# A change to a kernel

A Trainium2 kernel in Tile for eight cores. Each change is traced through the code before it is run; then its result is given, and at the end why.

## The inputs

From the reference program:

~~~python
kernel_name = 'mk_cond_seq_d1_seqx_r4_a1ac83'
~~~

The reference program's inputs, by name, type and shape, before any split over the cores:

~~~text
x: bfloat16 [8, 512, 256]
cond_1024: bfloat16 [8, 256]
L0_cond_ln1_w: bfloat16 [256]
L0_cond_ln1_b: bfloat16 [256]
L0_cond_ln2_w: bfloat16 [256]
L0_cond_ln2_b: bfloat16 [256]
L0_cond_wq: bfloat16 [256, 256]
L0_cond_bq: bfloat16 [256]
L0_cond_wk: bfloat16 [256, 256]
L0_cond_bk: bfloat16 [256]
L0_cond_wv: bfloat16 [256, 256]
L0_cond_bv: bfloat16 [256]
L0_cond_wo: bfloat16 [256, 256]
L0_cond_bo: bfloat16 [256]
L0_cond_wt_attn: bfloat16 [256, 512]
L0_cond_bt_attn: bfloat16 [512]
L0_cond_wt_ffn: bfloat16 [256, 512]
L0_cond_bt_ffn: bfloat16 [512]
L0_cond_w1: bfloat16 [256, 1024]
L0_cond_b1: bfloat16 [1024]
L0_cond_w2: bfloat16 [1024, 256]
L0_cond_b2: bfloat16 [256]
~~~

## The kernel

This version passes the check below.

~~~python
import numpy as np
from contextlib import ExitStack
from concourse import bass, mybir, masks
from concourse.libnrt import PhysicalAddress, logical_to_physical_core_id
from concourse.kernels.custom_comms.operand import get_peer_info
DT = mybir.dt
BF = DT.bfloat16
F32 = DT.float32
AF = mybir.ActivationFunctionType
OP = mybir.AluOpType
AX = mybir.AxisListType
ET = mybir.EngineType
P = "L0_cond_"
EPS = 1e-5
def input_shard_spec():
    return {
        "x": (("core_a", "core_b", "hbm"), None, None),
        "cond_1024": (("core_a", "core_b", "hbm"), None),
    }
def chip_cores(arm):
    base = arm.logical - arm.logical % 8
    return arm.logical % 8, [
        PhysicalAddress.from_phys(logical_to_physical_core_id(base + r, arm.node_id_4), node_id=arm.node_id_4)
        for r in range(8)
    ]
def kernel(tc, ins, outs):
    nc = tc.nc
    out = outs[0]
    W = {k[len(P):]: v for k, v in ins.items() if k.startswith(P)}
    with ExitStack() as es:
        const = es.enter_context(tc.sbuf_pool(name="const", bufs=1))
        work = es.enter_context(tc.sbuf_pool(name="work", bufs=2))
        ppool = es.enter_context(tc.sbuf_pool(name="ppool", bufs=10))
        pS = es.enter_context(tc.psum_pool(name="pS", bufs=2))
        pE = es.enter_context(tc.psum_pool(name="pE", bufs=3))
        pO = es.enter_context(tc.psum_pool(name="pO", bufs=1))
        every = const.tile([128, 8, 4, 256], BF, name="every")
        cc = es.enter_context(tc.collective(replica_groups=[list(range(8))], shared_outs=[every[:]], sems=3))
        def row(ap, n):
            return ap[:].rearrange("(a b) -> a b", b=n)
        def wide(nm, c, d):
            t = const.tile([128, c, d], BF, name="w_" + nm)
            return t, W[nm][:, :].rearrange("(c p) d -> p c d", p=128)
        x = const.tile([128, 4, 256], BF, name="x")
        rows = const.tile([10, 128], BF, name="rows")
        rows2 = const.tile([18, 128], BF, name="rows2")
        qkrows = const.tile([8, 128], BF, name="qkrows")
        brow = const.tile([1, 256], BF, name="brow")
        b2b = const.tile([128, 256], BF, name="b2b")
        rowoff = {}
        for base, lst in ((2, (("ln1_w", 2), ("ln1_b", 2), ("bt_attn", 4))),
                          (10, (("ln2_w", 2), ("ln2_b", 2), ("bt_ffn", 4), ("b1", 8), ("bv", 2)))):
            for nm, k in lst:
                rowoff[nm] = (base, k)
                base += k
        def load_row(eng, nm):
            o, k = rowoff[nm]
            t, o = (rows, o) if o < 10 else (rows2, o - 10)
            eng.dma_start(out=t[o:o + k, :], in_=row(W[nm], 128))
        def load_qk(eng, i, nm):
            eng.dma_start(
                out=qkrows[4 * i:4 * i + 4, :].rearrange("g (j e) -> g j e", e=32)[:, :, 1:17],
                in_=W[nm][:].rearrange("(g j e) -> g j e", g=4, e=16))
        wta, wta_d = wide("wt_attn", 2, 512)
        w_q, wq_d = wide("wq", 2, 256)
        w_k, wk_d = wide("wk", 2, 256)
        wv, wv_d = wide("wv", 2, 256)
        wo, wo_d = wide("wo", 2, 256)
        wtf, wtf_d = wide("wt_ffn", 2, 512)
        w1, w1_d = wide("w1", 2, 1024)
        w2, w2_d = wide("w2", 8, 256)
        dummy = const.tile([128, 512], BF, name="dummy")
        nc.vector.memset(dummy[:], 0.0)
        nc.vector.memset(qkrows[:], 0.0)
        epsc = const.tile([128, 1], F32, name="epsc")
        nc.vector.memset(epsc[:], EPS)
        xsrc = ins["x"][0, :, :].rearrange("(p t) d -> p t d", t=4)
        nc.sync.dma_start(out=x[:, 0:2, :], in_=xsrc[:, 0:2, :])
        nc.scalar.dma_start(out=x[:, 2:4, :], in_=xsrc[:, 2:4, :])
        load_row(nc.gpsimd, "ln1_w")
        load_row(nc.gpsimd, "ln1_b")
        nc.scalar.dma_start(out=rows[0:2, :], in_=ins["cond_1024"][0, :].rearrange("(a b) -> a b", b=128))
        load_row(nc.gpsimd, "bt_attn")
        nc.sync.dma_start(out=wta[:], in_=wta_d)
        nc.sync.dma_start(out=w_q[:], in_=wq_d)
        nc.sync.dma_start(out=w_k[:], in_=wk_d)
        nc.scalar.preload_act_table_set("natural_log_exp_and_others")
        ident = const.tile([128, 128], BF, name="ident")
        masks.make_identity(nc, ident[:])
        load_qk(nc.gpsimd, 0, "bq")
        load_qk(nc.gpsimd, 1, "bk")
        wqp = const.tile([128, 2, 16, 32], BF, name="wqp")
        wkp = const.tile([128, 2, 16, 32], BF, name="wkp")
        nc.vector.memset(wqp[:], 0.0)
        nc.vector.memset(wkp[:], 0.0)
        ones = const.tile([1, 128], BF, name="ones")
        nc.vector.memset(ones[:], 1.0)
        kadd = const.tile([128, 4], F32, name="kadd")
        nc.gpsimd.memset(kadd[:], 0.0)
        for j in range(4):
            nc.gpsimd.memset(kadd[32 * j:32 * j + 1, :], 1.0)
        for c in range(2):
            nc.gpsimd.tensor_copy(wqp[:, c, :, 1:17], w_q[:, c, :].rearrange("p (h e) -> p h e", e=16))
        for c in range(2):
            nc.gpsimd.tensor_copy(wkp[:, c, :, 1:17], w_k[:, c, :].rearrange("p (h e) -> p h e", e=16))
        nms = []
        for i in range(4):
            t = const.tile([128, 4, 32], BF, name=f"nm{i}")
            nc.gpsimd.memset(t[:], 0.0)
            nms.append(t)
        vaug = const.tile([128, 4, 16, 17], BF, name="vaug")
        nc.gpsimd.memset(vaug[:, :, :, 16:17], 1.0)
        nc.sync.dma_start(out=wv[:], in_=wv_d)
        nc.sync.dma_start(out=wo[:], in_=wo_d)
        nc.sync.dma_start(out=wtf[:], in_=wtf_d)
        for nm in ("bv", "ln2_w", "ln2_b", "bt_ffn", "b1"):
            load_row(nc.sync, nm)
        nc.sync.dma_start(out=brow[:], in_=row(W["bo"], 256))
        nc.sync.dma_start(out=w1[:], in_=w1_d)
        nc.sync.dma_start(out=w2[:], in_=w2_d)
        nc.sync.dma_start(out=b2b[:], in_=W["b2"][:].partition_broadcast(128))
        vec = const.tile([128, 28], F32, name="vec")
        vecb = const.tile([128, 28], BF, name="vecb")
        qkb = const.tile([128, 8], F32, name="qkb")
        def col(nm):
            o, k = rowoff[nm]
            return vec[:, o:o + k]
        def modvec_pe(wt, nm):
            ps = pE.tile([128, 4], F32, name="ps_t" + nm, tag="E")
            for j in range(4):
                for c in range(2):
                    nc.tensor.matmul(ps[:, j:j + 1], wt[:, c, j * 128:(j + 1) * 128], vecb[:, c:c + 1], start=(c == 0), stop=(c == 1))
            return ps
        def modvec_dve(ps, btname, wname, bname, nm):
            u = const.tile([128, 4], F32, name="u" + nm)
            nc.vector.tensor_add(u[:], ps[:], col(btname))
            A = const.tile([128, 2], F32, name="A" + nm)
            B = const.tile([128, 2], F32, name="B" + nm)
            nc.vector.scalar_tensor_tensor(A[:], u[:, 2:4], 1.0, col(wname), op0=OP.add, op1=OP.mult)
            nc.vector.scalar_tensor_tensor(B[:], u[:, 2:4], 1.0, col(bname), op0=OP.add, op1=OP.mult)
            nc.vector.tensor_add(B[:], B[:], u[:, 0:2])
            return A, B
        es.enter_context(tc.manual_schedule(engines={ET.PE, ET.Activation, ET.DVE}))
        OM = pO.tile([128, 512], F32, name="OM")
        def warm(n):
            for _ in range(n):
                S = pS.tile([128, 2, 512], F32, name="S", tag="S")
                nc.tensor.matmul(S[:, 0, :], dummy[:, 0:128], dummy[:], start=True, stop=True)
        z = const.tile([128, 4, 256], BF, name="z")
        st = const.tile([128, 4, 6], F32, name="st1")
        mv = const.tile([128, 4, 2], F32, name="mv1")
        rs = const.tile([128, 4], F32, name="rs1")
        for t in range(4):
            nc.vector.bn_stats(st[:, t, :], x[:, t, :])
        for t in range(4):
            nc.vector.bn_aggr(mv[:, t, :], st[:, t, :])
        nc.scalar.activation(rs[:], mv[:, :, 1], AF.Ln, bias=epsc[:, 0:1])
        nc.scalar.activation(rs[:], rs[:], AF.Exp, scale=-0.5)
        warm(11)
        ps_r = pE.tile([128, 512], BF, name="ps_r", tag="E")
        nc.tensor.transpose(ps_r[:, 0:10], rows[:, :], ident[0:10, 0:10])
        nc.vector.tensor_copy(vecb[:, 0:10], ps_r[:, 0:10])
        nc.vector.tensor_copy(vec[:, 0:10], ps_r[:, 0:10])
        ps1 = modvec_pe(wta, "1")
        A1, B1 = modvec_dve(ps1, "bt_attn", "ln1_w", "ln1_b", "1")
        for t in range(4):
            nc.vector.tensor_scalar(z[:, t, :], x[:, t, :], mv[:, t, 0:1], rs[:, t:t + 1], op0=OP.subtract, op1=OP.mult)
        warm(10)
        ps_q = pE.tile([128, 512], BF, name="ps_q", tag="E")
        nc.tensor.transpose(ps_q[:, 0:8], qkrows[:, :], ident[0:8, 0:8])
        nc.vector.tensor_copy(qkb[:], ps_q[:, 0:8])
        nc.vector.tensor_add(qkb[:, 4:8], qkb[:, 4:8], kadd[:])
        xnT = const.tile([128, 2, 512], BF, name="xnT")
        zT = [pE.tile([128, 512], BF, name=f"zT{c}", tag="E") for c in range(2)]
        for t in range(4):
            for c in range(2):
                nc.tensor.transpose(zT[c][:, t * 128:(t + 1) * 128], z[:, t, c * 128:(c + 1) * 128], ident[:])
        nc.vector.tensor_scalar(xnT[:, 0, :], zT[0][:], A1[:, 0:1], B1[:, 0:1], op0=OP.mult, op1=OP.add)
        nc.scalar.activation(xnT[:, 1, :], zT[1][:], AF.Identity, bias=B1[:, 1:2], scale=A1[:, 1:2])
        qT = [const.tile([128, 512], BF, name=f"qT{i}") for i in range(4)]
        kT = [const.tile([128, 512], BF, name=f"kT{i}") for i in range(4)]
        def proj(which, hg, eng, t0=0, t1=4):
            wp, lst, off = (wqp, qT, 0) if which == "q" else (wkp, kT, 4)
            ts_ = slice(t0 * 128, t1 * 128)
            ps = pE.tile([128, 512], F32, name="ps_qk", tag="E")
            for c in range(2):
                nc.tensor.matmul(ps[:, ts_], wp[:, c, 4 * hg:4 * hg + 4, :].rearrange("p h e -> p (h e)"), xnT[:, c, ts_], start=(c == 0), stop=(c == 1))
            bias = qkb[:, off + hg:off + hg + 1]
            if eng == "v":
                nc.vector.tensor_scalar_add(lst[hg][:, ts_], ps[:, ts_], bias)
            else:
                nc.scalar.activation(lst[hg][:, ts_], ps[:, ts_], AF.Identity, bias=bias)
        def vproj(half):
            ps = pE.tile([128, 2, 256], F32, name="ps_v", tag="E")
            for i in range(2):
                kt = 2 * half + i
                for c in range(2):
                    nc.tensor.matmul(ps[:, i, :], xnT[:, c, kt * 128:(kt + 1) * 128], wv[:, c, :], start=(c == 0), stop=(c == 1))
            nc.scalar.copy(vaug[:, 2 * half:2 * half + 2, :, 0:16], ps[:].rearrange("p k (h e) -> p k h e", e=16))
        proj("q", 0, "v", 0, 1)
        proj("k", 0, "a")
        proj("q", 1, "v", 0, 1)
        proj("k", 1, "a")
        xb = const.tile([128, 4, 256], F32, name="xb")
        L = {}
        def late1():
            ps = pE.tile([128, 512], BF, name="ps_r2", tag="E")
            nc.tensor.transpose(ps[:, 0:18], rows2[:, :], ident[0:18, 0:18])
            nc.scalar.copy(vecb[:, 10:28], ps[:, 0:18])
            nc.scalar.copy(vec[:, 10:28], ps[:, 0:18])
        def late2():
            L["ps"] = modvec_pe(wtf, "2")
        def late3():
            L["AB2"] = modvec_dve(L["ps"], "bt_ffn", "ln2_w", "ln2_b", "2")
        def late4():
            ps = pE.tile([128, 256], F32, name="ps_bo", tag="E")
            o = rowoff["bv"][0]
            for c in range(2):
                nc.tensor.matmul(ps[:], vecb[:, o + c:o + c + 1].to_broadcast([128, 128]), wo[:, c, :], start=(c == 0), stop=False)
            nc.tensor.matmul(ps[:], ones[:, :], brow[:, :], start=False, stop=True)
            bob = const.tile([128, 256], F32, name="bob")
            nc.scalar.copy(bob[:], ps[:])
            for t in range(4):
                nc.gpsimd.tensor_add(xb[:, t, :], bob[:], x[:, t, :])
        x1 = const.tile([128, 4, 256], F32, name="x1")
        x1b = const.tile([128, 4, 256], F32, name="x1b")
        x2T = const.tile([128, 2, 512], BF, name="x2T")
        hT = const.tile([128, 8, 512], BF, name="hT")
        y = const.tile([128, 4, 256], BF, name="y")
        O = OM[:, 0:272].rearrange("p (h e) -> p h e", e=17)
        mT = OM[:, 272:400]
        Pb, Q2 = {}, {}
        def pair(p):
            u = p // 2
            hg = u % 4
            return u // 4, hg, 2 * ((p % 2) ^ (hg // 2))
        def s_pe(p):
            qt, hg, j0 = pair(p)
            S = pS.tile([128, 2, 512], F32, name="S", tag="S")
            for i in range(2):
                r = slice(32 * (j0 + i), 32 * (j0 + i) + 17)
                nc.tensor.matmul(S[:, i, :], qT[hg][r, qt * 128:(qt + 1) * 128], kT[hg][r, :], start=True, stop=True)
            return S
        def s_max(p, S):
            qt, hg, j0 = pair(p)
            nc.vector.tensor_reduce(nms[hg][:, j0:j0 + 2, 0], S[:], axis=AX.X, op=OP.max, negate=True)
        def shift(u):
            qt, hg = u // 4, u % 4
            nc.tensor.matmul(mT, nms[hg][:].rearrange("p j e -> p (j e)"), ident[:], start=True, stop=False)
            nc.tensor.matmul(mT, ident[:], qT[hg][:, qt * 128:(qt + 1) * 128], start=False, stop=True)
            q2 = work.tile([128, 128], BF, name="q2", bufs=4)
            nc.scalar.copy(q2[:], mT)
            Q2[u] = q2
        def scoresT(p):
            qt, hg, j0 = pair(p)
            Es = [pE.tile([128, 4, 128], F32, name="E", tag="E") for i in range(2)]
            for kt in range(4):
                for i in range(2):
                    r = slice(32 * (j0 + i), 32 * (j0 + i) + 17)
                    nc.tensor.matmul(Es[i][:, kt, :], kT[hg][r, kt * 128:(kt + 1) * 128], Q2[p // 2][r, :], start=True, stop=True)
            for i in range(2):
                Pt = ppool.tile([128, 4, 128], BF, name="Pt")
                nc.scalar.activation(Pt[:], Es[i][:], AF.Exp, scale=0.25)
                Pb[(p // 2, j0 + i)] = Pt
        def av(u):
            hg = u % 4
            for j in range(4):
                Pt = Pb[(u, j)]
                h = 4 * hg + j
                for kt in range(4):
                    nc.tensor.matmul(O[:, h, :], Pt[:, kt, :], vaug[:, kt, h, :], start=(kt == 0), stop=(kt == 3))
        T = {}
        def post(qt):
            qs = slice(qt * 128, (qt + 1) * 128)
            def s1():
                rec = work.tile([128, 16], F32, name="rec")
                nc.vector.reciprocal(rec[:], O[:, :, 16])
                on = work.tile([128, 16, 16], BF, name="on")
                nc.vector.tensor_mul(on[:], O[:, :, 0:16], rec[:].unsqueeze(2).to_broadcast([128, 16, 16]))
                T["on"] = on
            def s2():
                ps = pE.tile([128, 2, 128], BF, name="oT_ps", tag="E")
                onf = T["on"][:].rearrange("p h e -> p (h e)")
                for c in range(2):
                    nc.tensor.transpose(ps[:, c, :], onf[:, c * 128:(c + 1) * 128], ident[:])
                oT = work.tile([128, 2, 128], BF, name="oT")
                nc.vector.tensor_copy(oT[:], ps[:])
                T["oT"] = oT
            def s3():
                ps = pE.tile([128, 256], F32, name="w_ps", tag="E")
                for c in range(2):
                    nc.tensor.matmul(ps[:], T["oT"][:, c, :], wo[:, c, :], start=(c == 0), stop=(c == 1))
                nc.vector.tensor_add(x1[:, qt, :], ps[:], xb[:, qt, :])
                st2 = work.tile([128, 6], F32, name="st2")
                mv2 = work.tile([128, 2], F32, name="mv2")
                nc.vector.bn_stats(st2[:], x1[:, qt, :])
                nc.vector.bn_aggr(mv2[:], st2[:])
                rs2 = work.tile([128, 1], F32, name="rs2")
                nc.scalar.activation(rs2[:], mv2[:, 1:2], AF.Ln, bias=epsc[:, 0:1])
                nc.scalar.activation(rs2[:], rs2[:], AF.Exp, scale=-0.5)
                nc.gpsimd.tensor_add(x1b[:, qt, :], x1[:, qt, :], b2b[:])
                T["mv2"], T["rs2"] = mv2, rs2
            def s4():
                z2 = work.tile([128, 256], BF, name="z2")
                nc.vector.tensor_scalar(z2[:], x1[:, qt, :], T["mv2"][:, 0:1], T["rs2"][:, 0:1], op0=OP.subtract, op1=OP.mult)
                T["z2"] = z2
            def s5():
                A2, B2 = L["AB2"]
                ps = pE.tile([128, 2, 128], BF, name="zT2", tag="E")
                for c in range(2):
                    nc.tensor.transpose(ps[:, c, :], T["z2"][:, c * 128:(c + 1) * 128], ident[:])
                for c in range(2):
                    nc.vector.tensor_scalar(x2T[:, c, qs], ps[:, c, :], A2[:, c:c + 1], B2[:, c:c + 1], op0=OP.mult, op1=OP.add)
            return [s1, s2, s3, s4, s5]
        def ffn1(t0, t1, f):
            n = (t1 - t0) * 128
            ts_ = slice(t0 * 128, t1 * 128)
            ps = pE.tile([128, 512], F32, name="h_ps", tag="E")
            for c in range(2):
                nc.tensor.matmul(ps[:, 0:n], w1[:, c, f * 128:(f + 1) * 128], x2T[:, c, ts_], start=(c == 0), stop=(c == 1))
            o = rowoff["b1"][0] + f
            nc.scalar.activation(hT[:, f, ts_], ps[:, 0:n], AF.Gelu, bias=vec[:, o:o + 1])
        def ffn2(t):
            ps = pE.tile([128, 256], F32, name="y_ps", tag="E")
            for f in range(8):
                nc.tensor.matmul(ps[:], hT[:, f, t * 128:(t + 1) * 128], w2[:, f, :], start=(f == 0), stop=(f == 7))
            nc.vector.tensor_add(y[:, t, :], ps[:], x1b[:, t, :])
        outv = out[:, :, :].rearrange("r (p t) d -> p r t d", t=4)
        def ship(i, t0, t1):
            for arm in tc.SwitchCoreId([ET.Pool, ET.SP], n=128):
                rank, pas = chip_cores(arm)
                if rank == 0:
                    if i == 0:
                        cc.wait_entry_barrier(synchronizes=[])
                    nc.sync.dma_start(out=outv[:, 0, t0:t1, :], in_=y[:, t0:t1, :])
                    inc = sum(bin(get_peer_info(pas[r], arm.pa).peer_dma_mask).count("1") for r in range(1, 8))
                    cc.wait_inc(cc.sems[i], inc, acquire=[every[:, :, t0:t1, :]])
                    nc.sync.dma_start(out=outv[:, 1:8, t0:t1, :], in_=every[:, 1:8, t0:t1, :])
                else:
                    p = get_peer_info(arm.pa, pas[0])
                    cc.remote_dma(every[:, rank, t0:t1, :], y[:, t0:t1, :], remote_sem=cc.sems[i],
                                  pid=p.peer_pid, routing_id=p.peer_routing_id, dma_engine_mask=p.peer_dma_mask)
        plan = {}
        def at(t, fn, *a):
            plan.setdefault(t, []).append((fn, a))
        LAG = 4
        NP = 32
        at(1, proj, "k", 2, "a")
        at(2, proj, "q", 2, "a", 0, 1)
        at(3, proj, "k", 3, "a")
        at(4, proj, "q", 3, "a", 0, 1)
        at(5, vproj, 0)
        at(6, vproj, 1)
        at(7, proj, "q", 0, "a", 1, 4)
        at(8, late1)
        at(9, proj, "q", 1, "a", 1, 4)
        at(10, late2)
        at(11, proj, "q", 2, "a", 1, 4)
        at(12, late3)
        at(12, late4)
        at(13, proj, "q", 3, "a", 1, 4)
        for u in range(16):
            at(2 * u + 7, av, u)
        for qt in range(3):
            b = 8 * qt + 6 + 7
            for k, fn in enumerate(post(qt)):
                at(b + 1 + k, fn)
        b = 8 + 6 + 7 + 6
        G = b
        for f in range(8):
            at(b, ffn1, 0, 2, f)
        at(b + 1, ffn2, 0)
        at(b + 2, ffn2, 1)
        at(b + 2, ship, 0, 0, 2)
        for p in range(NP + LAG):
            if p < NP:
                S = s_pe(p)
            if p >= LAG:
                scoresT(p - LAG)
            if p < NP:
                s_max(p, S)
            if p % 2 == 1 and p >= 3 and p // 2 - 1 < 16:
                shift(p // 2 - 1)
            for fn, a in plan.pop(p, []):
                fn(*a)
        for t in sorted(plan):
            for fn, a in plan[t]:
                fn(*a)
        for fn in post(3):
            fn()
        for f in range(8):
            ffn1(2, 3, f)
        for f in range(8):
            ffn1(3, 4, f)
        ffn2(2)
        ship(1, 2, 3)
        ffn2(3)
        ship(2, 3, 4)
~~~

## The check

Each version is built for the chip and then run in the instruction-level simulator with its race detector on. The run must end, and the outputs must be finite and agree with the reference within bounds. A version can fail by a data race, a semaphore race, a deadlock, NaN or inf, wrong values, a read of memory that it has not written, or a refusal by the build. The simulator fills memory that was never written with NaN and refuses most reads of bytes that still belong to an earlier tile. Tile gives a tile its slot at its first write; tiles of one tag take their slots in the order in which the code first writes them, while other ready work may be reordered; a deadlock over slots is found when the kernel is built.

## Change 1, to the kernel above

~~~diff
--- before.py
+++ after.py
@@ -230,10 +230,10 @@
         O = OM[:, 0:272].rearrange("p (h e) -> p h e", e=17)
         mT = OM[:, 272:400]
         Pb, Q2 = {}, {}
+        flip = {}
         def pair(p):
             u = p // 2
-            hg = u % 4
-            return u // 4, hg, 2 * ((p % 2) ^ (hg // 2))
+            return u // 4, u % 4, 2 * ((p % 2) ^ flip[u])
         def s_pe(p):
             qt, hg, j0 = pair(p)
             S = pS.tile([128, 2, 512], F32, name="S", tag="S")
@@ -343,49 +343,57 @@
         plan = {}
         def at(t, fn, *a):
             plan.setdefault(t, []).append((fn, a))
-        LAG = 4
         NP = 32
-        at(1, proj, "k", 2, "a")
-        at(2, proj, "q", 2, "a", 0, 1)
-        at(3, proj, "k", 3, "a")
-        at(4, proj, "q", 3, "a", 0, 1)
-        at(5, vproj, 0)
-        at(6, vproj, 1)
-        at(7, proj, "q", 0, "a", 1, 4)
+        FT = 8 + 6 + 7 + 5
+        NF = 4
+        at(0, proj, "k", 2, "a")
+        at(1, proj, "q", 2, "a", 0, 1)
+        at(2, proj, "k", 3, "a")
+        at(3, proj, "q", 3, "a", 0, 1)
+        at(3, vproj, 0)
+        at(4, vproj, 1)
+        at(6, proj, "q", 0, "a", 1, 4)
         at(8, late1)
-        at(9, proj, "q", 1, "a", 1, 4)
+        at(8, proj, "q", 1, "a", 1, 4)
         at(10, late2)
-        at(11, proj, "q", 2, "a", 1, 4)
+        at(10, proj, "q", 2, "a", 1, 4)
         at(12, late3)
-        at(12, late4)
-        at(13, proj, "q", 3, "a", 1, 4)
+        at(12, proj, "q", 3, "a", 1, 4)
+        at(14, late4)
+        for k in range(8):
+            at(FT + k // 2, ffn1, 0, 2, k)
+        at(FT + NF, ffn2, 0)
+        at(FT + NF + 1, ffn2, 1)
+        at(FT + NF + 1, ship, 0, 0, 2)
+        epos = {}
+        step = 0
+        for e in range(NP):
+            step = max(step, e + 4)
+            while FT <= step < FT + NF:
+                step += 1
+            epos[step] = e
+            step += 1
+        estep = {e: t for t, e in epos.items()}
         for u in range(16):
-            at(2 * u + 7, av, u)
+            at(estep[2 * u + 1] + 2, av, u)
         for qt in range(3):
-            b = 8 * qt + 6 + 7
+            b = estep[8 * qt + 7] + 2
             for k, fn in enumerate(post(qt)):
                 at(b + 1 + k, fn)
-        b = 8 + 6 + 7 + 6
-        G = b
-        for f in range(8):
-            at(b, ffn1, 0, 2, f)
-        at(b + 1, ffn2, 0)
-        at(b + 2, ffn2, 1)
-        at(b + 2, ship, 0, 0, 2)
-        for p in range(NP + LAG):
-            if p < NP:
-                S = s_pe(p)
-            if p >= LAG:
-                scoresT(p - LAG)
-            if p < NP:
-                s_max(p, S)
-            if p % 2 == 1 and p >= 3 and p // 2 - 1 < 16:
-                shift(p // 2 - 1)
-            for fn, a in plan.pop(p, []):
+        for t in range(max(estep.values()) + 3):
+            if t % 2 == 1 and t >= 3 and t // 2 - 1 < 16:
+                shift(t // 2 - 1)
+            if t < NP:
+                if t % 2 == 0:
+                    flip[t // 2] = 1 - pair(epos[t])[2] // 2 if t in epos else 0
+                S = s_pe(t)
+            if t in epos:
+                scoresT(epos[t])
+            if t < NP:
+                s_max(t, S)
+            for fn, a in plan.pop(t, []):
                 fn(*a)
-        for t in sorted(plan):
-            for fn, a in plan[t]:
-                fn(*a)
+        assert not plan, plan.keys()
         for fn in post(3):
             fn()
         for f in range(8):
~~~

### Trace

1. The diff, hunk by hunk.
   - `pair`: `hg // 2` becomes `flip[u]`, a Python dict. It touches the row slices of qT, kT and Q2, the columns of nms and the keys of Pb.
   - Start of the plan: `LAG` goes, `FT = 26` and `NF = 4` come. The proj and vproj steps move earlier and late4 moves from 12 to 14. Touched: tag E of pE, qT, kT, vaug, xb.
   - ffn1(0, 2, k) is planned two per step from FT, with ffn2 and ship after. Touched: x2T, hT, y, `cc.sems[0]`.
   - `epos`/`estep`: scoresT leaves a gap for the ffn1 steps. av and post hang on `estep`. Touched: ppool, q2, OM.
   - The main loop: shift moves to the head of a step, the drain loop goes, an assert comes.

2. Values of `epos`. For e = 0..21, step = e + 4, so e = 21 falls at t = 25. For e = 22, step is 26, inside 26..29, and the while loop pushes it to 30. After that step = e + 8, so e = 31 falls at 39. The loop runs t = 0..41. The last planned av is av(15) at 39 + 2 = 41 and the last planned post stage is s5 of post(2) at 38, so `assert not plan` holds.

3. Is `flip[u]` set before use? It is set at t = 2u, just before `s_pe(t)`. `pair(epos[t])` asks for u = e // 2 with e ≤ t - 4, set earlier. Values: u = 0..3 give 0, 0, 1, 1; u = 4 sees e = 4 with flip[2] = 1 and gives 0. The pattern equals `hg // 2` up to u = 13. u = 14 (t = 28, not in epos) gives 0, and u = 15 (e = 22, flip[11] = 1, j0 = 2) gives 0. Each u keeps one value, and the two p of a u cover j0 = 0 and 2, so nms and Pb are filled whole. Within a pair the two row tiles write `S[:, 0]` and `S[:, 1]`, or Es[0] and Es[1], each a 2 KiB bank of its own. The row-tile rule of the Trainium skill's PSUM page is kept inside each call.

4. shift(u) runs at t = 2u + 3 and reads nms[hg], written by s_max at 2u and 2u + 1. The next overwrite is s_max(2u + 8). scoresT(2u) runs at 2u + 4 or later, so Q2[u] exists. q2 has bufs=4: shift(15) at t = 33 takes the slot of Q2[11], last read by scoresT(23) at t = 31. Closed.

5. Projections against first use: k2 at 0 and q2 at 1 for s_pe(4); k3 at 2 and q3 at 3 for s_pe(6). The (1, 4) parts come at 6, 8, 10, 12 for s_pe(8), (10), (12), (14). vproj at 3 and 4 precedes av(0) at 7. late4 at 14 writes xb, and s3 of post(0) reads it at 16. All are emitted before their readers.

6. Slots. ppool: before the gap, just before av(u) at 2u + 7, scoresT has emitted e up to 2u + 3, so 4u + 8 tiles less 4u freed is 8 live, within 10; after the gap both come four steps later, with the same count. In the gap no new Pt is made. pE: the ps of late2 is held from t = 10 to late3 at 12. Two slots remain for the pair of Es, and proj waits only on ACT exps that are already issued. No cycle arises.

7. OM. Each O group is four consecutive matmuls and each mT group two, so no start clears a group that is still open. s1 of post(0), post(1) and post(2) falls at 14, 22 and 34. The next qt's first av falls at 15, 23 and 35. The denominators are read before they are overwritten.

8. Does ffn1 at FT find x2T written? It reads `x2T[:, c, ts_]` with t0 = 0, t1 = 2, columns 0..255. Columns 0..127 come from s5 of post(0): b = estep[7] + 2 = 13, s5 at 13 + 1 + 4 = 18. Columns 128..255 come from s5 of post(1): b = estep[15] + 2 = 19 + 2 = 21, s5 at 21 + 5 = 26. FT = 8 + 6 + 7 + 5 = 26, the same step. In the passing version ffn1 stood at 8 + 6 + 7 + 6 = 27, one step later.

9. Within step 26 the order is that of insertion: `plan.setdefault(t, []).append((fn, a))`. The loop `at(FT + k // 2, ffn1, 0, 2, k)` stands above the loop `at(b + 1 + k, fn)`. Thus plan[26] begins with ffn1(0, 2, 0) and ffn1(0, 2, 1), and s5 of post(1) comes after both.

10. Could another writer have filled columns 128..255? x2T is written only in s5, with `qs = slice(qt * 128, (qt + 1) * 128)`. There is no memset and no DMA into it. It is one const tile made once, so nothing older lies under that name. Its slot was given at post(0)'s write, so the tile exists with half of the needed columns unwritten.

11. Could scheduling repair it? Dependencies follow the order in which instructions are traced. A read before the write becomes a WAR edge, so s5 waits for the two ffn1 calls. PE and DVE are also under `manual_schedule`. The wrong order is enforced on every run, so it is no race. It is no deadlock either, because ffn1 needs nothing from s5.

12. What the read yields: the bytes were never written, so the simulator supplies NaN. The moving operand of `nc.tensor.matmul(ps[:, 0:n], ...)` is NaN in columns 128..255, so those 128 columns of h_ps are NaN, and the Gelu puts them in hT[:, 0, 128:256] and hT[:, 1, 128:256]. ffn2(1) sums over f = 0..7, so y[:, 1, :] is NaN and `ship(0, 0, 2)` would send it. f = 2..7 are emitted at 27..29, after s5, and are sound.

13. Remaining places: ffn2(0) at 30 and ffn2(1) at 31 follow all the ffn1 steps. x1b for tiles 0 and 1 is written at 16 and 24. ship(0) keeps its semaphore and destination, and y[:, 0:2] is written before it. Nothing else is found.

14. Forecast: one fault, certain on every schedule. The first two ffn1 calls are emitted before post(1)'s s5 and read the second 128 columns of x2T unwritten. The cause is a read of unwritten memory, which could also be reported as such (G). Since the bytes belong to no earlier tile and are filled with NaN, the first visible sign should be NaN in h_ps and hT.

Verdict before the run: it produces NaN or inf (chance of passing: 3 in 100).

### Result

The version read memory that it had not written, or went out of bounds.

~~~text
concourse.bass_interp.WorkerFailure: Worker process crashed during simulation: 1 (exit code 1), 2 (exit code 1), 3 (exit code 1), 4 (exit code 1), 5 (exit code 1), 6 (exit code 1), 7 (exit code 1), 8 (exit code 1)
Worker 1 raised RuntimeError: Attempt to read data for sbuf tensor x2T_320 (id: 55) accessed memory that's partially uninitialized
(The other workers' errors are in this exception's `raised`, and on stderr.)
~~~

## Trying a fix

Steps 8 to 12 found this fault. The `x2T_320` that worker 1 names is their `x2T`, "partially uninitialized" because only post(0)'s half was written; all eight workers crashed. Registering the ffn1 loop after the post loop puts s5 first in `plan[26]` and keeps the gap.

~~~diff
--- before.py
+++ after.py
@@ -361,6 +361,4 @@
         at(12, proj, "q", 3, "a", 1, 4)
         at(14, late4)
-        for k in range(8):
-            at(FT + k // 2, ffn1, 0, 2, k)
         at(FT + NF, ffn2, 0)
         at(FT + NF + 1, ffn2, 1)
@@ -381,4 +379,6 @@
             for k, fn in enumerate(post(qt)):
                 at(b + 1 + k, fn)
+        for k in range(8):
+            at(FT + k // 2, ffn1, 0, 2, k)
         for t in range(max(estep.values()) + 3):
             if t % 2 == 1 and t >= 3 and t // 2 - 1 < 16:
~~~

With s5 of post(1) ahead of ffn1(0, 2, 0) in `plan[26]`, all 256 columns are written before any read. The zT2 tile is also read before the first h_ps tile needs a slot. ffn2 stays at 30 and 31, behind ffn1 at 26 to 29. Counts in ppool, q2 and tag E are unchanged. What remains is a fault hidden behind the stop, in the flipped pairs or the later ship; the recount finds none. Chance of passing: 92 in 100.

The patched version passed the check.

The run confirms that the order of registration was the fault and that nothing behind it stops the check; the patched version was not run on a chip. It cures the fault: every column is written before ffn1 reads it. `FT = 26` and the gap of 26 to 29 stay, so no part of the change is given up. The first ffn1 calls do follow s5 of post(1) within one step, so its DVE writes stand directly before them.

## Why change 1 failed

Tile takes dependencies from the traced order, so a later write cannot serve an earlier read, and the simulator refuses the read. The first kernel was protected twice: its ffn1 stood at step 27, s5 at 26, and its post loop filled `plan` before its ffn1 loop.

A chip would be harmed too: f = 0 and 1 of hT for tile 1 would come from whatever SBUF holds and pass through ffn2(1) into the output (not run).

The trace in hindsight. The trace found the cause, but its forecast of the first sign was wrong, and so was the verdict of NaN or inf. Steps 8 to 10 decided it. Step 12 is false in "so the simulator supplies NaN": the message shows the read itself refused, so no NaN reached h_ps. Step 14 is false in "the first visible sign should be NaN in h_ps and hT": the first sign was the refused read of x2T. Its own remark that the read could be reported directly was right. The patched version keeps the gap of 26 to 29, so its passing run bears out what steps 3 and 6 say of `flip` and the slots.

To carry over. When hand-scheduled work shares a step number with its producer, compare the order in which the two are appended to that step, not only the step numbers. A consumer traced before the sole writer of part of its operand reads unwritten bytes, and the simulator may refuse that read before any NaN spreads.
